# A change to a kernel

A Trainium2 kernel in raw Bass. Each change is traced through the code before it is run; then its result is given, and at the end why.

## The inputs

From the reference program:

~~~python
kernel_name = 'mk_adaln_d2_jaxref_r8_0104d7'
~~~

The reference program's inputs, by name, type and shape:

~~~text
L0_attn_x: float32 [8, 512, 128]
L0_attn_Wqkv: float32 [128, 384]
L0_attn_Wproj: float32 [128, 128]
L0_attn_bproj: float32 [128]
L0_attn_alpha: float32 [16]
L0_attn_beta: float32 [16]
L0_attn_gamma: float32 [16]
L0_attn_A: float32 [4, 16, 16]
L0_attn_Wphi1: float32 [4, 16, 8]
L0_attn_bphi1: float32 [4, 8]
L0_attn_Wphi2: float32 [4, 8, 2]
L0_attn_bphi2: float32 [4, 2]
L0_attn_Wpsi1: float32 [4, 16, 16]
L0_attn_bpsi1: float32 [4, 16]
L0_attn_ln_g: float32 [4, 16]
L0_attn_ln_b: float32 [4, 16]
L0_attn_Wpsi2: float32 [4, 16, 2]
L0_attn_bpsi2: float32 [4, 2]
L0_attn_mixing: float32 [4]
L0_attn_temp_scale: float32 []
L0_ffn_router_kernel_DE: float32 [128, 8]
L0_ffn_kernel_gating_EDF: float32 [8, 128, 256]
L0_ffn_kernel_up_EDF: float32 [8, 128, 256]
L0_ffn_kernel_down_EFD: float32 [8, 256, 128]
L0_c: float32 [8, 128]
L0_wmod: float32 [128, 768]
L1_attn_w_qkv: float32 [384, 128]
L1_attn_w_out: float32 [128, 128]
L1_attn_b_out: float32 [128]
L1_ffn_router_w: float32 [32, 128]
L1_ffn_router_bias: float32 [32]
L1_ffn_gate_w: float32 [32, 128, 128]
L1_ffn_up_w: float32 [32, 128, 128]
L1_ffn_down_w: float32 [32, 128, 128]
L1_ffn_sgate_w: float32 [512, 128]
L1_ffn_sup_w: float32 [512, 128]
L1_ffn_sdown_w: float32 [128, 512]
L1_c: float32 [8, 128]
L1_wmod: float32 [128, 768]
~~~

## The kernel

This version passes the check below. Parts that the changes do not touch are left out, as marked.

~~~python
from contextlib import ExitStack
import concourse.bass as bass
from concourse import mybir
F32 = mybir.dt.float32
F32R = mybir.dt.float32r
U32 = mybir.dt.uint32
ALU = mybir.AluOpType
ACT = mybir.ActivationFunctionType
AX = mybir.AxisListType
P = 128
NH = 16
HD = P // NH
HG = 4
NG = NH // HG
TOK = 512
NT = TOK // P
TEMPERATURE = 0.72
EPS = 1e-5
EXPERTS = [8, 32]
PER_EXPERT = [2, 1]
SHARED = [0, 4]
TOPK = [2, 4]
CHUNKS = [EXPERTS[l] * PER_EXPERT[l] + SHARED[l] for l in range(2)]
SHIFT_ROWS = 2
COPY0 = 8
M_SA, M_CA, M_GA, M_GAB, M_SB, M_CB, M_GB, M_PER = 0, 1, 2, 3, 4, 5, 6, 7
M_VAL = 14
M_COLS = 16
GT = NT * HG
NS = NG * GT
TLAG = GT + 6
PV_LAG = [2, 3]
P_TILES = 8
KZ_SLOTS = 3
Q_SLOT = [0, 1, 2, 0]
CHUNK_STEP = [4, 2]
CHUNK0 = 18
LAGS = [{"spread": 0, "gate": 0, "silu": 1, "weigh": 1, "up": 2, "hidden": 3, "down": 5},
        {"spread": 0, "gate": 0, "silu": 1, "weigh": 1, "up": 2, "hidden": 3, "down": 4}]
LAST_SLOT = 97
X_KINDS = ("mean1", "centre1", "var1", "rstd1", "norm1", "h_hi", "h_lo", "route_mm", "route1", "route2", "route3",
           "route4", "route5", "route_exp", "route_exp2", "w_tr", "w_hi", "spread", "gate", "silu", "weigh", "up", "hidden",
           "down", "result")
C_ID, C_ONES = 0, 128
C_LOQ, C_LOK, C_LOS, C_LOW, C_ONE2 = 256, 257, 258, 259, 260
C_HEAD = 264
C_RQ, C_RK = 280, 296
C_RT = 312
C_BM = 440
C_IOTA = 504
C_SEL = 536
C_COLS = 568
K_WQ, K_WK, K_P1, K_P2, K_A, K_PS1, K_PS2 = 0, 128, 256, 288, 296, 360, 424
K_BP1, K_BP2, K_BS1, K_G, K_B, K_BS2, K_MIX, K_TEMP, K_GAMMA = 432, 433, 434, 435, 436, 437, 438, 439, 440
K_BO = 441
K_C = 443
K_COLS = 459
A_Q, A_K, A_V, A_O, A_COLS = 0, 512, 1024, 1152, 1280
def kernel_body(nc, xT, attw, alpha, beta, modw, consts, kaw, ffg, ffu, ffd0, ffg1, ffu1, ffd1,
                                 router0, router1, rbias, outT):
    NB = xT.shape[0]
    ctx = ExitStack()
    with ctx:
        def sb(name, shape, dt=F32):
            return ctx.enter_context(nc.sbuf_tensor(name, shape, dt))
        def sem(name):
            return ctx.enter_context(nc.semaphore(name))
        w_rows = nc.dram_tensor("w_rows", [2, NB, max(EXPERTS), TOK], F32, kind="Internal").ap()
        x1T = nc.dram_tensor("x1T", [NB, P, TOK], F32, kind="Internal").ap()
        ps = ctx.enter_context(nc.psum_tensor("ps", [P, 8, TOK], F32))
        B_S = [[0, 1], [0]]
        B_ST, B_PV, B_MISC, B_ACC = 2, 4, 5, 7
        B_G, B_U = [6, 1], [6, 6]
# ... lines 74 to 80 left out
        MC = max(CHUNKS)
# ... lines 82 to 153 left out
        N_CONST = 9
# ... lines 155 to 157 left out
        D_HM, D_KD, D_QK, D_AX, D_PS, D_SQ, D_LNG, D_TERM, D_ALL = (
            PRE["hm"], PRE["kd"], PRE["qk"], PRE["ax"], PRE["psi"], PRE["sq"], PRE["lng"], PRE["term"], PRE["all"])
        def sems(l):
            names = ("xn_in xa_in x_out mbnr mbar mbxr mom0 cent0 sqd0 logv0 rstd0 norm0 hr0 "
                     "mom1 cent1 sqd1 logv1 rstd1 norm1 hr1 stk_mm stk_t stk_r kzr s_mm s_red "
                     "sh_b sh_c sh_mm sh_t sh_r sh_q st_mm p_r pv o_c o_tr o_rc o_n a_tr a_ev proj xa1 xa2 "
                     "hhir hlor rt_mm rt_d rt_e w_c w_tr w_r w_out g_mm u_mm sil_r a_r t_r h_r dn xf").split()
            if l == 1:
                names += ["sq_p", "y_p", "ln_p", "e_r", "l_r"]
            return {n: sem(f"{n}{l}") for n in names}
        S = [sems(0), sems(1)]
# ... lines 169 to 173 left out
        PIECE = 4
        def pieces(l):
            return [(m, c0, min(PIECE, CHUNKS[l] - c0)) for m in range(2) for c0 in range(0, CHUNKS[l], PIECE)]
        def split_count(l, n):
            return l * len(pieces(0)) + n
        def staged(n):
            return ebuf[:, n % 4, :]
        srcx = [xT, x1T]
        dstx = [x1T, outT]
        STK = [("k", 0), ("q", 0), ("v", 0)] + [(w, t) for t in range(1, NG) for w in "kq"]
        STK_K = [STK.index(("k", t)) for t in range(NG)]
        STK_Q = [STK.index(("q", t)) for t in range(NG)]
        SPLITS = [n for n, (w, _) in enumerate(STK) if w != "v"]
        def at(b, per, k):
            reg, off = b
            return off * per + k if reg is None else reg * per + (off * per + k)
        def index(b):
            reg, off = b
            return off if reg is None else reg + off
        def is_batch(b, k):
            return b[0] is None and b[1] == k
        def wait(eng, semaphore, value):
            if not isinstance(value, int) or value > 0:
                eng.wait_ge(semaphore, value)
        def slots(l, attention, experts, following, weights):
            EC, NCH, STEP = EXPERTS[l] * PER_EXPERT[l], CHUNKS[l], CHUNK_STEP[l]
            for g in range(LAST_SLOT + 1):
                chunk = {kind: (g - CHUNK0 - lag) // STEP for kind, lag in LAGS[l].items()
                         if experts and g >= CHUNK0 + lag and (g - CHUNK0 - lag) % STEP == 0
                         and (g - CHUNK0 - lag) // STEP < NCH}
                u = g - TLAG
                if attention and g == 0:
                    yield "load_attention", 0
                if following and g == (40 if attention or experts else 0):
                    yield "load_next", 0
                if attention:
                    for t in range(NG):
                        if t >= 1 and g == GT * t - 9:
                            yield "k_hi", t
                        if t >= 1 and g == GT * t - 7:
                            yield "q_hi", t
                        if g == GT * t + 19:
                            yield "shift_hi", t
                        if g == GT * t + 40 + l:
                            yield "sums", t
                    if g == 95:
                        yield "a_copy", 0
                if following and g in (87, 89):
                    yield "k_hi" if g == 87 else "q_hi", 0
                if experts and g == 17:
                    yield "w_hi", 0
                if attention:
                    if l == 1 and 1 <= u <= NS:
                        yield "cubic", u - 1
                    if g < NS:
                        yield "score", g
                    if 0 <= u < NS:
                        yield "turned", u
                    if l == 1 and u >= 3 and u % 2 and (u - 3) // 2 < NS // 2:
                        yield "recip", (u - 3) // 2
                if weights and g >= 3 and (g - 3) % 4 == 0 and (g - 3) // 4 < len(pieces(l)):
                    yield "split", (g - 3) // 4
                for kind in ("hidden", "silu", "weigh"):
                    if kind in chunk and (kind != "weigh" or chunk[kind] < EC):
                        yield kind, chunk[kind]
                v = u - 5 - l
                if attention and v >= 0 and v % 4 == 0 and v // 4 < NG * NT:
                    yield "pv", v // 4
                if attention:
                    for t in range(NG):
                        if t >= 1 and g == GT * t - 9:
                            yield "k_lo", t
                        if t >= 1 and g == GT * t - 7:
                            yield "q_lo", t
                        if g == GT * t + 19:
                            yield "shift_lo", t
                        if g == GT * t + 43:
                            yield "heads", t
                if following:
                    if g == 69:
                        yield "centre0", 0
                    if g == 73:
                        yield "rstd0", 0
                    if g == 75:
                        yield "norm0", 0
                    if g in (87, 89):
                        yield "k_lo" if g == 87 else "q_lo", 0
                    if g == 93:
                        yield "v_copy", 0
                if experts:
                    for slot, kind in ((1, "centre1"), (5, "rstd1"), (6, "norm1"), (7, "h_hi"), (8, "h_lo"),
                                       (11, "route1"), (12, "route_exp"), (12, "route2"), (13, "route3"),
                                       (14, "route4"), (15, "route_exp2"), (15, "route5"),
                                       (CHUNK0 + STEP * (NCH - 1) + LAGS[l]["down"] + 2, "result")):
                        if g == slot:
                            yield kind, 0
                if attention and g == 97:
                    yield "add", 0
                if "spread" in chunk and chunk["spread"] < EC and chunk["spread"] % PER_EXPERT[l] == 0:
                    yield "spread", chunk["spread"] // PER_EXPERT[l]
                for kind in ("gate", "up", "down"):
                    if kind in chunk:
                        yield kind, chunk[kind]
                if attention:
                    for t in range(NG):
                        if t >= 1 and g == GT * t - 10:
                            yield "k_mm", t
                        if t >= 1 and g == GT * t - 8:
                            yield "q_mm", t
                        if g == GT * t + 18:
                            yield "shift_tr", t
                        if g == GT * t + 42:
                            yield "sums_tr", t
                    if g == 94:
                        yield "a_tr", 0
                    if g == 96:
                        yield "proj", 0
                if following:
                    for slot, kind in ((68, "mean0"), (72, "var0"), (86, "k_mm"), (88, "q_mm"), (92, "v_mm")):
                        if g == slot:
                            yield kind, 0
                if experts:
                    for slot, kind in ((0, "mean1"), (4, "var1"), (10, "route_mm"), (16, "w_tr")):
                        if g == slot:
                            yield kind, 0
        N_KINDS = ("load_next", "mean0", "centre0", "var0", "rstd0", "norm0")
        def phases(eng, emit, before):
            def phase(l, attention, experts, following, weights=False):
                for kind, n in slots(l, attention, experts, following, weights):
                    first = n == 0 and kind in ("k_mm", "k_hi", "k_lo", "q_mm", "q_hi", "q_lo", "v_mm", "v_copy")
                    if first or kind in N_KINDS:
                        ln, b = following
                    elif kind in X_KINDS:
                        ln, b = l, experts
                    else:
                        ln, b = l, attention
                    emit(ln, kind, n, b)
            phase(0, None, None, (0, (None, 0)))
            for l in range(2):
                phase(l, (None, 0), None, (l, (None, 1)), True)
                before(l, (None, 1))
                with eng.Fori(1, NB - 1) as i:
                    before(l, (i, 0))
                    phase(l, (i, 0), (i, -1), (l, (i, 1)))
                before(l, (None, NB - 1))
                phase(l, (None, NB - 1), (None, NB - 2), None)
                phase(l, None, (None, NB - 1), (1, (None, 0)) if l == 0 else None)
        @block.sync
        def _(sp):
            sp.dma_start(cst[:, :], consts).then_inc(c_in, 16)
            sp.dma_start(kw, kaw).then_inc(c_in, 16)
            for l in range(2):
                sp.dma_start(stage[:, l * 768:(l + 1) * 768], modw[l]).then_inc(c_in, 16)
            sp.dma_start(aw[:, :], attw[0]).then_inc(c_in, 16)
            sp.dma_start(alph, alpha.partition_broadcast(P)).then_inc(c_in, 16)
            sp.dma_start(bet[:, :], beta.partition_broadcast(P)).then_inc(c_in, 16)
            sp.dma_start(rw[0][:, :], router0).then_inc(c_in, 16)
            sp.dma_start(rw[1][:, :], router1).then_inc(c_in, 16)
            sp.dma_start(rb[:, :], rbias.partition_broadcast(P)).then_inc(w_in, 16)
            sp.dma_start(xn[:, :], xT[0, :, :]).then_inc(px_in, 16)
            with sp.Fori(1, NB) as i:
                sp.wait_ge(lcent, i)
                sp.dma_start(xn[:, :], xT[i, :, :]).then_inc(px_in, 16)
            sp.wait_ge(lcent, NB)
            def route(l, b):
                sp.wait_ge(S[l]["w_r"], at(b, 1, 1))
                sp.dma_start(w_rows[l, index(b), 0:EXPERTS[l], :], wt[0:EXPERTS[l], :]).then_inc(S[l]["w_out"], 16)
                sp.wait_ge(S[l]["w_out"], at(b, 16, 16))
            def spread(l, b, e):
                if e >= 2:
                    sp.wait_ge(S[l]["t_r"], at(b, EXPERTS[l] * PER_EXPERT[l], (e - 1) * PER_EXPERT[l]))
                sp.dma_start(wbr[:, e % 2, :], w_rows[l, index(b), e, :].partition_broadcast(P))                    .then_inc(wb_in[e % 2], 16)
            def load_next(l, b):
                wait(sp, S[l]["cent0"], at(b, 1, 0))
                if l == 1:
                    sp.wait_ge(S[0]["x_out"], at(b, 16, 16))
                    sp.wait_ge(S[0]["cent0"], NB)
                sp.dma_start(xn[:, :], srcx[l][index(b), :, :]).then_inc(S[l]["xn_in"], 16)
            def load_attention(l, b):
                wait(sp, S[l]["xa1"], at(b, 1, 0))
                if l == 1:
                    sp.wait_ge(S[0]["x_out"], at(b, 16, 16))
                    sp.wait_ge(S[0]["xa1"], NB)
                sp.dma_start(xa[:, :], srcx[l][index(b), :, :]).then_inc(S[l]["xa_in"], 16)
            def store(l, b):
                sp.wait_ge(S[l]["xf"], at(b, 1, 1))
                sp.dma_start(dstx[l][index(b), :, :], xe[:, :]).then_inc(S[l]["x_out"], 16)
            def emit(l, kind, n, b):
                if kind == "load_next":
                    load_next(l, b)
                elif kind == "load_attention":
                    if l == 0 and is_batch(b, 0):
                        sp.wait_ge(pdve, D_ALL)
                    load_attention(l, b)
                elif kind == "w_hi":
                    route(l, b)
                elif kind == "spread":
                    spread(l, b, n)
                elif kind == "result":
                    store(l, b)
                elif kind == "split":
                    if n == 0:
                        if l == 1:
                            sp.wait_ge(S[0]["dn"], NB * CHUNKS[0])
                            sp.wait_ge(S[0]["h_r"], NB * CHUNKS[0])
                        sp.dma_start(wdn[:, 0:CHUNKS[l], :].rearrange("p a b -> p (a b)"), ffw[l][2])                            .then_inc(g_in, 16)
                    w, c0, k = pieces(l)[n]
                    if n >= 4:
                        sp.wait_ge(wsp, split_count(l, n - 3))
                        sp.wait_ge(wspd, split_count(l, n - 3))
                    sp.dma_start(staged(n), ffw[l][w][:, c0 * P:(c0 + k) * P]).then_inc(wstg[n % 4], 16)
                elif kind == "add" and l == 0 and is_batch(b, NB - 1):
                    sp.wait_ge(S[0]["proj"], NB)
                    sp.dma_start(aw[:, :], attw[1]).then_inc(w_in, 16)
            phases(sp, emit, lambda l, b: None)
# ... lines 389 to 391 left out
        def _(pool):
# ... lines 393 to 401 left out
            def after(last):
                if last[0] is not None:
                    pool.wait_ge(*last)
                    last[0] = None
            def emit(l, kind, n, b):
                s = S[l]
                if kind == "k_lo":
                    after(full)
                    pool.wait_ge(s["stk_r"], at(b, 9, STK_K[n] + 1))
                    wait(pool, s["st_mm"], at(b, NS, GT if n == KZ_SLOTS else 0))
                    pool.nop(nofuse=True)
                    for j in range(HG):
                        q = slice(32 * j, 32 * j + 32)
                        nc.gpsimd.tensor_copy(kz[q, n % KZ_SLOTS, j, :], kst[q, n % 2, :]).then_inc(s["kzr"], 1)
                    quad[:] = [s["kzr"], at(b, 16, 4 * n + 4)]
                elif kind == "shift_lo":
                    after(quad)
                    pool.wait_ge(s["sh_r"], at(b, 4, n + 1))
                    q = Q_SLOT[n]
                    nc.gpsimd.tensor_tensor(qst[:, q, :], qst[:, q, :].bitcast(F32), shr[:, :].bitcast(F32),
                                            ALU.add).then_inc(s["sh_q"], 1)
                    full[:] = [s["sh_q"], at(b, 4, n + 1)]
                elif kind == "weigh":
                    EC = EXPERTS[l] * PER_EXPERT[l]
                    after(quad)
                    pool.wait_ge(s["a_r"], at(b, CHUNKS[l], n + 1))
                    e = n // PER_EXPERT[l]
                    pool.wait_ge(wb_in[e % 2], at(b, 8 * EXPERTS[l], 8 * NB * EXPERTS[0] * l + 16 * (e // 2) + 16))
                    v = sil[:, n % 2, :]
                    nc.gpsimd.tensor_tensor(v, v, wbr[:, e % 2, :], ALU.mult).then_inc(s["t_r"], 1)
                    full[:] = [s["t_r"], at(b, EC, n + 1)]
            def before(l, b):
                full[0] = None
                quad[:] = [S[l]["kzr"], at(b, 16, 4)]
            phases(pool, emit, before)
        @block.tensor
        def _(pe):
# ... lines 439 to 446 left out
            def moments(i):
                pe.wait_ge(px_in, i * 16 + 16)
                wait(pe, lcent, i)
                mm(ps[:, 6, :], ones, xn[:, :], start=True, stop=True).then_inc(lmean, 1)
                pe.wait_ge(lsq, i + 1)
                wait(pe, llog, i)
                mm(ps[:, 7, :], ones, sq[:, :], start=True, stop=True).then_inc(lvar, 1)
            moments(0)
            with pe.Fori(1, NB) as i:
                moments(i)
            pe.wait_ge(pdve, D_HM)
            mm(ps[:, 1, 0:NB], kw[:, K_WQ:K_WQ + P], hsum[:, :], start=True, stop=True)
            mm(ps[:, 1, NB:2 * NB], kw[:, K_WK:K_WK + P], hsum[:, :], start=True, stop=True).then_inc(ppe, 1)
            pe.wait_ge(pdve, D_KD)
            for n, c in enumerate((C_RQ, C_RK)):
# ... lines 462 to 464 left out
            pe.wait_ge(pdve, D_QK)
            mm(ps[0:32, 3, 0:P], kw[0:16, K_P1:K_P1 + 32], kt[0:16, 0, :], start=True, stop=True).then_inc(ppe, 1)
            mm(ps[0:64, 4, 0:P], kw[0:16, K_A:K_A + 64], kt[0:16, 0, :], start=True, stop=True).then_inc(ppe, 1)
            pe.wait_ge(pdve, D_AX)
            mm(ps[0:64, 5, 0:P], kw[0:64, K_PS1:K_PS1 + 64], kt[0:64, 1, :], start=True, stop=True).then_inc(ppe, 1)
            pe.wait_ge(pdve, D_PS)
            mm(ps[0:64, 4, 0:P], cst[0:64, C_BM:C_BM + 64], kt[0:64, 2, :], start=True, stop=True).then_inc(ppe, 1)
            pe.wait_ge(pdve, D_SQ)
            mm(ps[0:64, 5, 0:P], cst[0:64, C_BM:C_BM + 64], kt[0:64, 4, :], start=True, stop=True).then_inc(ppe, 1)
            pe.wait_ge(pact, ACT_PH1)
            mm(ps[0:8, 2, 0:P], kw[0:32, K_P2:K_P2 + 8], kt[0:32, 5, :], start=True, stop=True).then_inc(ppe, 1)
            pe.wait_ge(pact, ACT_GELU)
            mm(ps[0:8, 3, 0:P], kw[0:64, K_PS2:K_PS2 + 8], kt[0:64, 9, :], start=True, stop=True).then_inc(ppe, 1)
            pe.wait_ge(pdve, D_TERM)
            mm(ps[:, 4, 0:P], cst[0:8, C_RT:C_RT + P], kt[0:8, 12, :], start=True, stop=True).then_inc(ppe, 1)
            pe.wait_ge(ones_set, 3)
            misc = [S[0]["cent0"], 0]
            def take(semaphore, value):
                wait(pe, *misc)
                misc[:] = [semaphore, value]
            def emit(l, kind, n, b):
                s = S[l]
                E, NCH = EXPERTS[l], CHUNKS[l]
                EC = E * PER_EXPERT[l]
                m = ps[:, B_MISC, :]
                if kind == "mean0":
                    pe.wait_ge(s["xn_in"], at(b, 16, 16))
                    take(s["cent0"], at(b, 1, 1))
                    mm(m, ones, xn[:, :], start=True, stop=True).then_inc(s["mom0"], 1)
                elif kind == "mean1":
                    pe.wait_ge(s["xa2"], at(b, 1, 1))
                    take(s["cent1"], at(b, 1, 1))
                    mm(m, ones, xe[:, :], start=True, stop=True).then_inc(s["mom1"], 1)
                elif kind in ("var0", "var1"):
                    k = kind[3]
                    pe.wait_ge(s["sqd" + k], at(b, 1, 1))
                    take(s["logv" + k], at(b, 1, 1))
                    mm(m, ones, sq[:, :], start=True, stop=True).then_inc(s["mom" + k], 1)
                elif kind in ("k_mm", "q_mm"):
                    if l == 1 and is_batch(b, 0):
# ... lines 505 to 507 left out
                    c = (A_K if kind == "k_mm" else A_Q) + n * P
                    mm(m, aw[:, c:c + P], h[:, :], start=True, stop=True).then_inc(s["stk_mm"], 1)
                elif kind == "v_mm":
                    take(s["stk_r"], at(b, 9, STK.index(("v", 0)) + 1))
# ... lines 512 to 515 left out
                elif kind == "score":
                    t, q, j = n // GT, n % GT // HG, n % HG
                    if n % GT == 0:
                        pe.wait_ge(s["kzr"], at(b, 16, 4 * t + 4))
                        pe.wait_ge(s["stk_r"], at(b, 9, STK_Q[t] + 1))
                    wait(pe, s["s_red"], at(b, NS, n + 1 - len(B_S[l])))
                    mm(ps[:, B_S[l][n % len(B_S[l])], :], qst[:, Q_SLOT[t], q * P:(q + 1) * P], kz[:, t % KZ_SLOTS, j, :],
                       start=True, stop=True).then_inc(s["s_mm"], 1)
                elif kind == "shift_tr":
                    pe.wait_ge(s["sh_c"], at(b, 4, n + 1))
# ... lines 526 to 529 left out
                elif kind == "turned":
                    t, k, j = n // GT, n % GT // HG, n % HG
                    if n % GT == 0:
                        pe.wait_ge(s["sh_q"], at(b, 4, t + 1))
                    wait(pe, s["p_r"] if l == 0 else s["y_p"], at(b, NS, n - 1))
                    mm(ps[:, B_ST + n % 2, :], kz[:, t % KZ_SLOTS, j, k * P:(k + 1) * P], qst[:, Q_SLOT[t], :],
                       start=True, stop=True).then_inc(s["st_mm"], 1)
                elif kind == "pv":
                    t, k = n // NT, n % NT
                    pe.wait_ge(s["p_r"], at(b, NS, 4 * n + 4) if l == 0 else at(b, NS // 2, 2 * n + 2))
                    if k == 0:
                        wait(pe, s["o_c"], at(b, 4, t))
                    if n == 0:
                        pe.wait_ge(s["stk_r"], at(b, 9, STK.index(("v", 0)) + 1))
                    for j in range(HG):
                        last = mm(ps[32 * j:32 * j + 32, B_PV, :], vx[:, k, HG * t + j, :],
                                  pr[:, (4 * n + j) % P_TILES, :], start=(k == 0), stop=(k == NT - 1))
                    last.then_inc(s["pv"], 1)
                elif kind == "sums_tr":
                    pe.wait_ge(s["o_c"], at(b, 4, n + 1))
# ... lines 550 to 553 left out
                elif kind == "a_tr":
                    pe.wait_ge(s["o_n"], at(b, 4, 4))
                    take(s["a_ev"], at(b, 1, 1))
                    for q in range(NT):
                        last = nc.tensor.transpose(m[:, q * P:(q + 1) * P], a[:, q, :], ident)
                    last.then_inc(s["a_tr"], 1)
                elif kind == "proj":
                    take(s["xa1"], at(b, 1, 1))
                    mm(m, aw[:, A_O:A_O + P], o[:, :], start=True, stop=True).then_inc(s["proj"], 1)
                elif kind == "route_mm":
                    pe.wait_ge(s["hr1"], at(b, 1, 1))
# ... lines 565 to 569 left out
                elif kind == "w_tr":
                    pe.wait_ge(s["w_c"], at(b, 1, 1))
                    take(s["w_r"], at(b, 1, 1))
                    for q in range(NT):
                        last = nc.tensor.transpose(m[:, q * P:(q + 1) * P], wd[:, q, :], ident)
                    last.then_inc(s["w_tr"], 1)
                elif kind in ("gate", "up"):
                    g = kind == "gate"
                    if g and n == 0:
                        pe.wait_ge(s["hhir"], at(b, 1, 1))
                        pe.wait_ge(s["hlor"], at(b, 1, 1))
                    if l == 0 and not g:
                        pe.wait_ge(s["a_r"], at(b, NCH, n + 1))
                    elif n >= 1:
                        pe.wait_ge(s["a_r" if l == 1 and g else "h_r"], at(b, NCH, n))
                    bank = ps[:, B_G[l] if g else B_U[l], :]
                    w = 0 if g else 1
                    mm(bank, wlo[:, w, n, :], hhi[:, :], start=True, stop=False)
                    mm(bank, whi[:, w, n, :], hlo[:, :], start=False, stop=False)
                    mm(bank, whi[:, w, n, :], hhi[:, :], start=False, stop=True).then_inc(s["g_mm" if g else "u_mm"], 1)
                elif kind == "down":
                    pe.wait_ge(s["h_r"], at(b, NCH, n + 1))
                    mm(ps[:, B_ACC, :], wdn[:, n, :], hid[:, n % 2, :], start=(n == 0), stop=(n == NCH - 1))\
                        .then_inc(s["dn"], 1)
            def before(l, b):
                misc[:] = [S[l]["xa1"], at(b, 1, 0)]
                if is_batch(b, 1):
                    pe.wait_ge(wsp, split_count(l, len(pieces(l))))
                    pe.wait_ge(wspd, split_count(l, len(pieces(l))))
                    pe.wait_ge(g_in, 16 * (l + 1))
            pe.wait_ge(pdve, D_ALL)
            phases(pe, emit, before)
        @block.scalar
        def _(act):
            act.preload_act_table_set("silu_and_others")
            act.wait_ge(c_in, 16 * N_CONST)
            nc.scalar.activation(sc[:, :, :], kw[:, K_C:K_C + 2 * NB].rearrange("p (a b) -> p a b", a=2),
                                 ACT.Silu).then_inc(pact, 1)
            act.wait_ge(ppe, PE_MOD)
            for g in range(2):
                last = nc.scalar.activation(mabs[:, :, g, :],
                                            ps[:, 0, 0:12 * NB].rearrange("p (a b c) -> p a b c", a=2, b=6)[
                                                :, :, 2 + 3 * g, :], ACT.Abs)
            last.then_inc(pact, 1)
# ... lines 614 to 631 left out
            def emit(l, kind, n, b):
                s = S[l]
                E, NCH = EXPERTS[l], CHUNKS[l]
# ... lines 635 to 646 left out
                elif kind in ("k_hi", "q_hi"):
                    p = STK.index((kind[0], n))
                    act.wait_ge(s["stk_mm"], at(b, 9, p + 1))
                    lo = cst[:, C_LOK:C_LOK + 1] if kind == "k_hi" else cst[:, C_LOQ:C_LOQ + 1]
                    nc.scalar.activation(hit[:, kind == "q_hi", :], m, ACT.Copy, scale=lo).then_inc(s["stk_t"], 1)
                elif kind == "shift_hi":
                    act.wait_ge(s["sh_mm"], at(b, 4, n + 1))
                    wait(act, s["sh_q"], at(b, 4, n))
                    nc.scalar.activation(shr[:, :], m, ACT.Copy, scale=cst[:, C_LOS:C_LOS + 1]).then_inc(s["sh_t"], 1)
                elif kind == "turned":
                    act.wait_ge(s["st_mm"], at(b, NS, n + 1))
                    if n % HG == 0:
                        wait(act, s["pv"], at(b, 16, n // HG - 1))
                    dst = pr[:, n % P_TILES, :]
                    src = ps[:, B_ST + n % 2, :]
# ... lines 662 to 665 left out
                elif kind == "recip":
                    act.wait_ge(s["y_p"], at(b, NS, 2 * n + 2))
                    v = pr[:, 2 * n % P_TILES:2 * n % P_TILES + 2, :]
                    nc.scalar.activation(v, v, ACT.Ln, scale=-1.0 / 6.0, bias=cst[:, C_ONE2 + 2:C_ONE2 + 3])\
                        .then_inc(s["ln_p"], 1)
                    act.wait_ge(s["ln_p"], at(b, NS // 2, n + 1))
                    nc.scalar.activation(v, v, ACT.Exp, scale=-1.0).then_inc(s["p_r"], 1)
                elif kind == "sums":
                    act.wait_ge(s["pv"], at(b, 16, NT * n + NT))
                    if n >= 1:
                        act.wait_ge(s["o_tr"], at(b, 4, n))
                    else:
                        wait(act, s["proj"], at(b, 1, 0))
                    nc.scalar.activation(o[:, :], ps[:, B_PV, :], ACT.Copy).then_inc(s["o_c"], 1)
                elif kind == "a_copy":
                    act.wait_ge(s["a_tr"], at(b, 1, 1))
                    if l == 0:
                        act.wait_ge(s["mbar"], at(b, 1, 1))
# ... lines 684 to 692 left out
                elif kind == "h_hi":
                    act.wait_ge(s["norm1"], at(b, 1, 1))
                    act.wait_ge(s["mbxr"], at(b, 1, 1))
                    o0 = l * M_PER + M_SB
                    nc.scalar.activation(hhi[:, :], xc[:, :], ACT.Identity, scale=mbx[:, o0 + 1:o0 + 2],
                                         bias=mbx[:, o0:o0 + 1]).then_inc(s["hhir"], 1)
                elif kind == "route_exp" or (kind == "route_exp2" and l == 0):
                    act.wait_ge(s["rt_d"], at(b, RT_N[l], RT_EXP if kind == "route_exp" else RT_EXP2))
                    nc.scalar.activation(ex[:, :, 0:E], lg[:, :, 0:E], ACT.Exp).then_inc(s["rt_e"], 1)
                elif kind == "w_hi":
                    act.wait_ge(s["w_tr"], at(b, 1, 1))
                    nc.scalar.activation(wt[:, :], m[0:32, :], ACT.Copy).then_inc(s["w_r"], 1)
                elif kind == "gate":
                    act.wait_ge(s["g_mm"], at(b, NCH, n + 1))
                    if n >= 2:
                        act.wait_ge(s["h_r"], at(b, NCH, n - 1))
                    v = sil[:, n % 2, :]
                    if l == 0:
                        nc.scalar.activation(v, ps[:, B_G[l], :], ACT.Tanh, scale=0.5).then_inc(s["sil_r"], 1)
                    else:
                        nc.scalar.activation(v, ps[:, B_G[l], :], ACT.Exp, scale=-1.0).then_inc(s["e_r"], 1)
                        act.wait_ge(s["e_r"], at(b, NCH, n + 1))
                        nc.scalar.activation(v, v, ACT.Ln, bias=1.0).then_inc(s["l_r"], 1)
                        act.wait_ge(s["l_r"], at(b, NCH, n + 1))
                        nc.scalar.activation(v, v, ACT.Exp, scale=-1.0).then_inc(s["sil_r"], 1)
            act.wait_ge(pdve, D_ALL)
            phases(act, emit, lambda l, b: None)
        @block.vector
        def _(dve):
            ve = nc.vector
            count = [0]
            def link(ins, name=None):
                count[0] += 1
                ins.then_inc(pdve, 1)
                dve.wait_ge(pdve, count[0])
                if name:
                    assert PRE[name] == count[0], (name, count[0])
# ... lines 730 to 747 left out
            def normed(i):
# ... lines 749 to 759 left out
                dve.wait_ge(lh, 2 * i + 2)
                ve.tensor_reduce(hsum[:, bass.ds(i, 1)], h[:, :], AX.X, ALU.add).then_inc(lsum, 1)
            normed(0)
            with dve.Fori(1, NB) as i:
# ... lines 764 to 799 left out
            def rt(s, l, b, step, ins):
                ins.then_inc(s["rt_d"], 1)
                dve.wait_ge(s["rt_d"], at(b, RT_N[l], step))
            def emit(l, kind, n, b):
                s = S[l]
                E, NCH = EXPERTS[l], CHUNKS[l]
                EC = E * PER_EXPERT[l]
                m = ps[:, B_MISC, :]
                def bc(t):
                    return t.unsqueeze(2).to_broadcast([P, NT, E])
                le, ee, re, me = lg[:, :, 0:E], ex[:, :, 0:E], rsc[:, :, 0:E], msk[:, :, 0:E]
                K = TOPK[l]
# ... lines 812 to 827 left out
                elif kind in ("norm0", "norm1"):
# ... lines 829 to 835 left out
                    dst, f = (h[:, :], mbn[:, 0:2]) if k == "0" else (h1, mbx[:, o0:o0 + 2])
                    ve.tensor_scalar(dst, xc[:, :], f[:, 1:2], f[:, 0:1], ALU.mult, ALU.add).then_inc(s["hr" + k], 1)
                elif kind == "h_lo":
                    dve.wait_ge(s["hr1"], at(b, 1, 1))
                    dve.wait_ge(s["hhir"], at(b, 1, 1))
                    ve.tensor_tensor(hlo[:, :], h1, hhi[:, :].bitcast(F32), ALU.subtract).then_inc(s["hlor"], 1)
                elif kind == "k_lo":
                    p = STK_K[n]
                    dve.wait_ge(s["stk_t"], at(b, 8, SPLITS.index(p) + 1))
                    wait(dve, s["kzr"], at(b, 16, 4 * n - 4))
                    ve.scalar_tensor_tensor(out=kst[:, n % 2, :], in0=m, scalar=cst[:, C_ONE2:C_ONE2 + 1],
                                            in1=hit[:, 0, :].bitcast(F32), op0=ALU.add, op1=ALU.subtract)\
                        .then_inc(s["stk_r"], 1)
                elif kind == "q_lo":
                    p = STK_Q[n]
                    dve.wait_ge(s["stk_t"], at(b, 8, SPLITS.index(p) + 1))
                    wait(dve, s["st_mm"], at(b, NS, GT if n == NG - 1 else 0))
                    ve.tensor_tensor(qst[:, Q_SLOT[n], :], m, hit[:, 1, :].bitcast(F32), ALU.subtract)\
                        .then_inc(s["stk_r"], 1)
                elif kind == "v_copy":
                    dve.wait_ge(s["stk_mm"], at(b, 9, STK.index(("v", 0)) + 1))
                    wait(dve, s["pv"], at(b, 16, 0))
                    ve.tensor_copy(vx[:, :, :, 0:HD], m.rearrange("p (a b c) -> p a b c", a=NT, b=NH))\
                        .then_inc(s["stk_r"], 1)
                elif kind == "score":
                    t, q, j = n // GT, n % GT // HG, n % HG
                    dve.wait_ge(s["s_mm"], at(b, NS, n + 1))
                    ve.tensor_reduce(mx[:, t, q, j:j + 1], ps[:, B_S[l][n % len(B_S[l])], :], AX.X, ALU.max).then_inc(s["s_red"], 1)
                    if n % GT == GT - 1:
                        dve.wait_ge(s["s_red"], at(b, NS, n + 1))
                        cols = shc[:, :, :].rearrange("p a (j r) -> p a j r", r=32)[:, :, :, 0:SHIFT_ROWS]
                        bg = bet[:, HG * t:HG * t + HG].unsqueeze(1).to_broadcast([P, NT, HG])
# ... lines 868 to 987 left out
RT_N = [16, 15]
RT_EXP = 3
RT_EXP2 = 12
PRE = {"hm": 24, "kd": 26, "qk": 27, "ax": 28, "psi": 29, "sq": 31, "lng": 33, "term": 36, "all": 39}
def layouts(np, d):
# ... lines 993 to 995 left out
    def stack(w):
        s = np.zeros((P, NG, HG, 32), np.float32)
        v = w.reshape(P, NG, HG, HD)
        for r in range(3):
            s[:, :, :, COPY0 + HD * r:COPY0 + HD * (r + 1)] = v
        return s.reshape(P, 512)
# ... lines 1002 to 1034 left out
    T = 4
# ... lines 1036 to 1067 left out
def kernel(**inputs):
# ... lines 1069 to 1075 left out
    for name, v in z.items():
        v = _np.ascontiguousarray(v)
        arrays[f"in_{name}"] = v
        args[name] = nc.dram_tensor(f"in_{name}", v.shape, _mybir.dt.from_np(v.dtype), kind="ExternalInput").ap()
    out = nc.dram_tensor("out_T", z["xT"].shape, _mybir.dt.float32, kind="ExternalOutput").ap()
# ... lines 1081 to 1084 left out
~~~

## The check

Each version is built for the chip and then run in the instruction-level simulator with its race detector on. The run must end, and the outputs must be finite and agree with the reference within bounds. A version can fail by a data race, a semaphore race, a deadlock, NaN or inf, wrong values, a read of memory that it has not written, or a refusal by the build. The simulator fills memory that was never written with NaN and refuses most reads of bytes that still belong to an earlier tile. The race detector takes semaphore waits and drains, with what follows from them, as order. Queue order serves between TensorE's matmuls and transposes, except in the row-tile case below; on another engine it does not order a compute instruction's write after an earlier compute instruction's read, whatever the distance. It also counts as data races, when nothing orders them, two engines on one PSUM bank and 32-partition quadrant, reads included; two matmuls from different row tiles of one tiling mode into one bank and quadrant; and two Pool instructions in which different Q7 cores both read or both write the same 16 partitions, the cores being counted from each operand's start partition. A wait on an engine's compute instruction covers its earlier compute instructions. Most reads of SBUF or PSUM bytes last written under another tensor's name are refused, padding included.

## Change 1, to the kernel above

~~~diff
--- before.py
+++ after.py
@@ -28,8 +28,9 @@
 M_COLS = 16
 GT = NT * HG
 NS = NG * GT
-TLAG = GT + 6
-PV_LAG = [2, 3]
+TLAG = [GT + 6, GT + 6]
+PV_LAG = [2, 4]
+AFTER = [1, 1]
 P_TILES = 8
 KZ_SLOTS = 3
 Q_SLOT = [0, 1, 2, 0]
@@ -37,7 +38,12 @@
 CHUNK0 = 18
 LAGS = [{"spread": 0, "gate": 0, "silu": 1, "weigh": 1, "up": 2, "hidden": 3, "down": 5},
         {"spread": 0, "gate": 0, "silu": 1, "weigh": 1, "up": 2, "hidden": 3, "down": 4}]
-LAST_SLOT = 97
+ORDER = [["load_attention", "load_next", "k_hi", "q_hi", "shift_hi", "sums", "a_copy", "w_hi", "cubic", "score",
+          "turned", "recip", "split", "hidden", "silu", "weigh", "gate", "up", "down", "pv", "k_lo", "q_lo",
+          "shift_lo", "heads", "v_copy", "centre0", "centre1", "rstd0", "norm0", "rstd1", "norm1", "h_hi", "h_lo",
+          "route1", "route_exp", "route2", "route3", "route4", "route_exp2", "route5", "result", "add", "spread",
+          "k_mm", "q_mm", "v_mm", "shift_tr", "sums_tr", "a_tr", "proj", "mean0", "var0", "mean1", "var1",
+          "route_mm", "w_tr"]] * 2
 X_KINDS = ("mean1", "centre1", "var1", "rstd1", "norm1", "h_hi", "h_lo", "route_mm", "route1", "route2", "route3",
            "route4", "route5", "route_exp", "route_exp2", "w_tr", "w_hi", "spread", "gate", "silu", "weigh", "up", "hidden",
            "down", "result")
@@ -195,107 +201,56 @@
         def wait(eng, semaphore, value):
             if not isinstance(value, int) or value > 0:
                 eng.wait_ge(semaphore, value)
+        def stacked(t, w, slot):
+            return [(slot, w + "_mm", t), (slot + 1, w + "_hi", t), (slot + 1, w + "_lo", t)]
         def slots(l, attention, experts, following, weights):
             EC, NCH, STEP = EXPERTS[l] * PER_EXPERT[l], CHUNKS[l], CHUNK_STEP[l]
-            for g in range(LAST_SLOT + 1):
-                chunk = {kind: (g - CHUNK0 - lag) // STEP for kind, lag in LAGS[l].items()
-                         if experts and g >= CHUNK0 + lag and (g - CHUNK0 - lag) % STEP == 0
-                         and (g - CHUNK0 - lag) // STEP < NCH}
-                u = g - TLAG
-                if attention and g == 0:
-                    yield "load_attention", 0
-                if following and g == (40 if attention or experts else 0):
-                    yield "load_next", 0
-                if attention:
-                    for t in range(NG):
-                        if t >= 1 and g == GT * t - 9:
-                            yield "k_hi", t
-                        if t >= 1 and g == GT * t - 7:
-                            yield "q_hi", t
-                        if g == GT * t + 19:
-                            yield "shift_hi", t
-                        if g == GT * t + 40 + l:
-                            yield "sums", t
-                    if g == 95:
-                        yield "a_copy", 0
-                if following and g in (87, 89):
-                    yield "k_hi" if g == 87 else "q_hi", 0
-                if experts and g == 17:
-                    yield "w_hi", 0
-                if attention:
-                    if l == 1 and 1 <= u <= NS:
-                        yield "cubic", u - 1
-                    if g < NS:
-                        yield "score", g
-                    if 0 <= u < NS:
-                        yield "turned", u
-                    if l == 1 and u >= 3 and u % 2 and (u - 3) // 2 < NS // 2:
-                        yield "recip", (u - 3) // 2
-                if weights and g >= 3 and (g - 3) % 4 == 0 and (g - 3) // 4 < len(pieces(l)):
-                    yield "split", (g - 3) // 4
-                for kind in ("hidden", "silu", "weigh"):
-                    if kind in chunk and (kind != "weigh" or chunk[kind] < EC):
-                        yield kind, chunk[kind]
-                v = u - 5 - l
-                if attention and v >= 0 and v % 4 == 0 and v // 4 < NG * NT:
-                    yield "pv", v // 4
-                if attention:
-                    for t in range(NG):
-                        if t >= 1 and g == GT * t - 9:
-                            yield "k_lo", t
-                        if t >= 1 and g == GT * t - 7:
-                            yield "q_lo", t
-                        if g == GT * t + 19:
-                            yield "shift_lo", t
-                        if g == GT * t + 43:
-                            yield "heads", t
-                if following:
-                    if g == 69:
-                        yield "centre0", 0
-                    if g == 73:
-                        yield "rstd0", 0
-                    if g == 75:
-                        yield "norm0", 0
-                    if g in (87, 89):
-                        yield "k_lo" if g == 87 else "q_lo", 0
-                    if g == 93:
-                        yield "v_copy", 0
-                if experts:
-                    for slot, kind in ((1, "centre1"), (5, "rstd1"), (6, "norm1"), (7, "h_hi"), (8, "h_lo"),
-                                       (11, "route1"), (12, "route_exp"), (12, "route2"), (13, "route3"),
-                                       (14, "route4"), (15, "route_exp2"), (15, "route5"),
-                                       (CHUNK0 + STEP * (NCH - 1) + LAGS[l]["down"] + 2, "result")):
-                        if g == slot:
-                            yield kind, 0
-                if attention and g == 97:
-                    yield "add", 0
-                if "spread" in chunk and chunk["spread"] < EC and chunk["spread"] % PER_EXPERT[l] == 0:
-                    yield "spread", chunk["spread"] // PER_EXPERT[l]
-                for kind in ("gate", "up", "down"):
-                    if kind in chunk:
-                        yield kind, chunk[kind]
-                if attention:
-                    for t in range(NG):
-                        if t >= 1 and g == GT * t - 10:
-                            yield "k_mm", t
-                        if t >= 1 and g == GT * t - 8:
-                            yield "q_mm", t
-                        if g == GT * t + 18:
-                            yield "shift_tr", t
-                        if g == GT * t + 42:
-                            yield "sums_tr", t
-                    if g == 94:
-                        yield "a_tr", 0
-                    if g == 96:
-                        yield "proj", 0
-                if following:
-                    for slot, kind in ((68, "mean0"), (72, "var0"), (86, "k_mm"), (88, "q_mm"), (92, "v_mm")):
-                        if g == slot:
-                            yield kind, 0
-                if experts:
-                    for slot, kind in ((0, "mean1"), (4, "var1"), (10, "route_mm"), (16, "w_tr")):
-                        if g == slot:
-                            yield kind, 0
+            pv0 = TLAG[l] + PV_LAG[l] + HG - 1
+            end = AFTER[l] + pv0 + 4 * (NG * NT - 1)
+            once = []
+            if attention:
+                once += [(0, "load_attention", 0)]
+                for t in range(NG):
+                    if t >= 1:
+                        once += stacked(t, "k", GT * t - 10) + stacked(t, "q", GT * t - 8)
+                    once += [(GT * t + 18, "shift_tr", t), (GT * t + 19, "shift_hi", t), (GT * t + 19, "shift_lo", t)]
+                    s = pv0 + GT * t + 4 * (NT - 1) + AFTER[l]
+                    s2 = s + (s + 1) % 2 + 1
+                    once += [(s, "sums", t), (s2, "sums_tr", t), (s2 + 1, "heads", t)]
+                e = end + end % 2 + 4
+                once += [(e, "a_tr", 0), (e + 1, "a_copy", 0), (e + 2, "proj", 0), (e + 3, "add", 0)]
+            if following:
+                k0 = TLAG[l] + NS
+                once += [(40 if attention or experts else 0, "load_next", 0), (68, "mean0", 0), (69, "centre0", 0),
+                         (72, "var0", 0), (73, "rstd0", 0), (75, "norm0", 0)]
+                once += stacked(0, "k", k0) + stacked(0, "q", k0 + 2) + [(end + 1 + (end + 1) % 2, "v_mm", 0), (end + 2 + (end + 1) % 2, "v_copy", 0)]
+            if experts:
+                once += [(0, "mean1", 0), (1, "centre1", 0), (4, "var1", 0), (5, "rstd1", 0), (6, "norm1", 0),
+                         (7, "h_hi", 0), (8, "h_lo", 0), (10, "route_mm", 0), (11, "route1", 0), (12, "route_exp", 0),
+                         (12, "route2", 0), (13, "route3", 0), (14, "route4", 0), (15, "route_exp2", 0),
+                         (15, "route5", 0), (16, "w_tr", 0), (17, "w_hi", 0),
+                         (CHUNK0 + STEP * (NCH - 1) + LAGS[l]["down"] + 2, "result", 0)]
+                for c in range(NCH):
+                    for kind, lag in LAGS[l].items():
+                        if kind == "spread":
+                            if c < EC and c % PER_EXPERT[l] == 0:
+                                once += [(CHUNK0 + STEP * c + lag, kind, c // PER_EXPERT[l])]
+                        elif kind != "weigh" or c < EC:
+                            once += [(CHUNK0 + STEP * c + lag, kind, c)]
+            if attention:
+                for n in range(NS):
+                    once += [(n, "score", n), (TLAG[l] + n, "turned", n)]
+                    if l == 1:
+                        once += [(TLAG[l] + n + 1, "cubic", n)]
+                        if n % 2:
+                            once += [(TLAG[l] + n + 2, "recip", n // 2)]
+                for n in range(NG * NT):
+                    once += [(pv0 + 4 * n, "pv", n)]
+            if weights:
+                once += [(3 + 4 * n, "split", n) for n in range(len(pieces(l)))]
+            once.sort(key=lambda e: (e[0], ORDER[l].index(e[1]), e[2]))
+            for _, kind, n in once:
+                yield kind, n
         N_KINDS = ("load_next", "mean0", "centre0", "var0", "rstd0", "norm0")
         def phases(eng, emit, before):
             def phase(l, attention, experts, following, weights=False):
~~~

### Trace

**Step 1. The diff, hunk by hunk.**
- Constants: `TLAG` becomes a list [22, 22], since GT = 4·4 = 16. `PV_LAG` goes from [2, 3] to [2, 4], and `AFTER = [1, 1]` is new.
- `LAST_SLOT` goes. `ORDER` ranks the kinds inside a slot, identically for both layers.
- `stacked` is new: mm at a slot, hi and lo one slot later.
- `slots` now builds (slot, kind, n) entries and sorts them by slot, `ORDER` rank, n. It generates every engine's program order. The affected places include bank 5 (`B_MISC`), bank 4 (`B_PV`), `pr`, `o`, `vx`, and the semaphores `stk_r`, `o_c`, `o_tr`, `pv`, `proj`. No shape or operand changes.

**Step 2. Slot numbers for l = 0, attention.**
pv0 = 22 + 2 + 4 − 1 = 27, and end = 1 + 27 + 4·15 = 88. The old code had v = u − 5, so pv began at 22 + 5 = 27: unchanged. For `sums`, s = 27 + 16t + 12 + 1 = 40 + 16t, the old value. s2 = s + 1 + 1 = 42 + 16t for `sums_tr`, and `heads` falls at 43 + 16t. At t = 0 these are 40, 42, 43; at t = 2 they are 72, 74, 75; at t = 3 they are 88, 90, 91. All match the old code.
The tail has e = 88 + 0 + 4 = 92, so `a_tr` 92, `a_copy` 93, `proj` 94, `add` 95. The old slots were 94, 95, 96, 97.

**Step 3. Slot numbers for l = 1.**
pv0 = 22 + 4 + 3 = 29 (old 28), end = 90, s = 42 + 16t, s2 = 44 + 16t, `heads` 45 + 16t. At t = 3: 90, 92, 93. The tail is e = 94, 95, 96, 97. `recip` n falls at TLAG + 2n + 3, as before. pv n needs recip 2n + 1, at slot 22 + 4n + 5 = 27 + 4n, which precedes 29 + 4n. ACT `turned` 4m waits for `pv` ≥ m − 1, so it needs pv m − 2, issued at 29 + 4m − 8 = 21 + 4m. The turned entry is at 22 + 4m, so no circular wait arises there.

**Step 4. Following-batch entries.**
k0 = 22 + 64 = 86: `k_mm` 86, `k_hi`/`k_lo` 87, `q_mm` 88, `q_hi`/`q_lo` 89, all as before. `v_mm` is at end + 1 + (end + 1) % 2. For l = 0 that is 88 + 1 + 1 = 90, and `v_copy` is at 88 + 2 + 1 = 91. The old slots were 92 and 93. For l = 1 they are 92 and 93.

**Step 5. Who else uses those slots?**
By step 2, `sums_tr` 3 is at 90 and `heads` 3 at 91 for l = 0. By step 3 they are 92 and 93 for l = 1. `v_mm` therefore shares its slot with `sums_tr` 3, and `v_copy` shares its slot with `heads` 3, in both layers. The old code had no such meeting in layer 0: 90/91 against 92/93. The order inside the slot now decides.
`ORDER` reads `"k_mm", "q_mm", "v_mm", "shift_tr", "sums_tr"`, so TensorE runs `v_mm` first and then `sums_tr`. `ORDER` also reads `"shift_lo", "heads", "v_copy"`, so VectorE runs `heads` first and then `v_copy`.

**Step 6. Do the two orders close a cycle?**
On TensorE, `v_mm` executes `take(s["stk_r"], at(b, 9, STK.index(("v", 0)) + 1))`. `take` first waits for the previous `misc` pair, then records this one. With b = batch 1, STK.index is 2, so the recorded pair is (`stk_r0`, 9 + 3 = 12). The next user of bank 5 must wait for `stk_r0` ≥ 12.
That increment comes from VectorE's `v_copy`: `ve.tensor_copy(vx..., m.rearrange(...)).then_inc(s["stk_r"], 1)`. Before it, `stk_r0` holds 9 from batch 0 plus one each from `k_lo` 0 and `q_lo` 0, that is 11.
The next bank-5 user is `sums_tr` 3 in the same slot. Its first line waits for `o_c` ≥ 4, met by ACT's `sums` 3 at slot 88. Its remaining lines (550 to 553) are left out. The printed bank map still bears on it: banks 0 and 1 are scores, 2 and 3 turned, 4 pv, 6 gate and up, 7 down, leaving 5 for transposes, just as `a_tr` and `w_tr` use `m` with `take`. Four fp32 128-column transposes fill a 2 KiB bank, so no corner of another bank is free for them.
VectorE meets `heads` 3 before `v_copy`. Its body is also left out, but `o_tr` is the transpose's completion signal and `heads` produces the normalised `a` that `a_tr` waits for through `o_n`, so it must wait for `o_tr` ≥ 4.
The chain is: `sums_tr` 3 waits for `stk_r0` 12, that is for `v_copy`; `v_copy` sits behind `heads` 3 on VectorE; `heads` 3 waits for the transposes of `sums_tr` 3. It is a cycle. The Trainium skill's PSUM page says VectorE queues are strict FIFO, so `v_copy` cannot overtake.

**Step 7. Could another engine break it?**
Only `v_copy` supplies the third `stk_r` increment of the batch. `k_lo` 1 and `q_lo` 1 of batch 1 come in the next phase, behind the blocked `heads` on VectorE. If `sums_tr` omitted the take, its transposes could overwrite V in bank 5 before `v_copy` reads it. That would give wrong values, but every printed bank-5 user on TensorE during the phases that shows its wait goes through `take`, which makes it the less likely reading.

**Step 8. Anything earlier?**
The opening phase is `phase(0, None, None, (0, (None, 0)))`. There `v_mm` is at 90 and `v_copy` at 91 without attention entries, so nothing meets them. The next phase has attention b = 0, no experts, and following batch 1. Its slots below 90 hold the old numbers. Bank-5 entries there are `k_mm` 6, 22, 38; `q_mm` 8, 24, 40; `shift_tr` 18, 34, 50, 66; `sums_tr` 42, 58, 74; `mean0` 68; `var0` 72; then 86 and 88. They are pairwise distinct, each read one slot later. `k_lo` against `kz` reuse keeps `wait(pool, s["st_mm"], ...)`.

**Step 9. The other places.**
- Moving `gate`, `up` and `down` ahead of `pv` keeps their own waits. Layer 0 `gate` c is at 18 + 4c and waits for `h_r` of chunk c − 1, whose `hidden` is at 17 + 4c.
- `v_copy` at 91 still waits for `pv` ≥ 16, and the last pv is at slot 87, so `vx` reuse is safe.
- The earlier tail at 92 follows `heads` 3 at 91 and its `o_n` wait.

**Step 10. Weighing.**
The first fault met is the shared slot 90/91 in the first attention phase of layer 0. It stops TensorE and VectorE on every schedule, before any output is stored. The open part is the unseen body of `sums_tr` and `heads`; an overwrite of V in bank 5 is the alternative. The forecast is a deadlock.

Verdict before the run: it deadlocks (chance of passing: 4 in 100).

### Result

The version deadlocked.

~~~text
DeadlockException: Deadlock detected!
simulate(): machine quiescent with 16 timeline(s) still parked — deadlock:
  Core 0: DVE waits for PE, PE waits for DVE.
  The program has branches, so an instruction said to be still to come may never run.
  Core 0: DVE is stuck at I-10098 (Reciprocal, kernel.py:846): o_tr0 (Sem155) is 3 and must be >= 4. PE I-2145 (Matmult, kernel.py:507) would add 1, but comes 3 instructions after I-2142, where PE is stuck; 8 more instructions would add to it.
  Core 0: PE is stuck at I-2142 (Matmult, kernel.py:507): stk_r0 (Sem141) is 11 and must be >= 12. DVE I-10104 (TensorCopy, kernel.py:813) would add 1, but comes 4 instructions after I-10098, where DVE is stuck; 15 more ins
~~~

## Trying a fix

Step 6 found this cycle: DVE's Reciprocal, likely in `heads` 3, needs `o_tr0` 4 but sees 3; PE needs `stk_r0` 12 but sees 11. `ORDER` must put `sums_tr` before `v_mm`, restoring the earlier sequence and matching `heads` before `v_copy`, in both layers.

~~~diff
--- before.py
+++ after.py
@@ -43,5 +43,5 @@
           "shift_lo", "heads", "v_copy", "centre0", "centre1", "rstd0", "norm0", "rstd1", "norm1", "h_hi", "h_lo",
           "route1", "route_exp", "route2", "route3", "route4", "route_exp2", "route5", "result", "add", "spread",
-          "k_mm", "q_mm", "v_mm", "shift_tr", "sums_tr", "a_tr", "proj", "mean0", "var0", "mean1", "var1",
+          "k_mm", "q_mm", "shift_tr", "sums_tr", "v_mm", "a_tr", "proj", "mean0", "var0", "mean1", "var1",
           "route_mm", "w_tr"]] * 2
 X_KINDS = ("mean1", "centre1", "var1", "rstd1", "norm1", "h_hi", "h_lo", "route_mm", "route1", "route2", "route3",
~~~

TensorE now issues `sums_tr` 3 before `v_mm`, while VectorE keeps `heads` 3 before `v_copy`. The transposes need only the earlier `stk_r0` count 11, so the cycle opens. The multiplied list mends slots 90/91 of layer 0 and 92/93 of layer 1 alike. The waits in `take` still protect bank 5. The remaining risk is a hidden fault in the shortened tail or in layer 1's later `pv`; the printed slots show none, so a pass is likely. Chance of passing: 90 in 100.

The patched version passed the check.

The pass confirms that putting `sums_tr` ahead of `v_mm` opens the cycle, and the check met no second fault behind it; the patched version was not run on a chip. It cures the fault and keeps the change's slots. It gives up only issuing `v_mm` before the transposes in their shared slot. The count of 11 for `sums_tr` rests on left-out lines of `q_mm` and `sums_tr`.

## Why change 1 failed

Where each user waits for the bank to be freed by the user before it, users of a single bank must be issued by the producing engine in the order in which the consuming engine frees it. The rule comes from the code's waits in `take`, and from the skill's PSUM page: VectorE's queue is strict FIFO and PE's matmuls run in program order. Before the change, separate slots kept the order: `sums_tr` 3 and `heads` 3 at 90 and 91, `v_mm` and `v_copy` at 92 and 93. A chip would therefore hang too (not run).

The trace in hindsight. Steps 5 and 6 decided it, and they hold. Step 6 inferred two waits from left-out bodies: the `take` in `sums_tr` and the `o_tr` wait in `heads`. The message bears both out. It also settles step 7's doubt, since the transposes do wait, so no overwrite of V in bank 5 came first. Layer 1's shared 92 and 93 were never reached in the failing run; the patched version still shares them, as it does 90 and 91 in layer 0, and passes because the two engines now agree on the order.

To carry over. When a schedule edit moves users of one single-slot PSUM bank, into one slot or past each other, compare their order on the producing engine with the order of their evacuations on the consuming engine; opposite orders close a cycle where each user waits for the bank to be freed and each evacuation waits for its data.
